# A change to a kernel

A Trainium2 kernel in raw Bass. Each change is traced through the code before it is run; then its result is given, and at the end why.

## The inputs

From the reference program:

~~~python
kernel_name = 'mk_flamingo_gated_d2_seqx_r8_61ada0'
~~~

The reference program's inputs, by name, type and shape:

~~~text
x: float32 [16, 128, 256]
ctx_2048: float32 [16, 128, 256]
mask_BxS2_bf1: bool [16, 128]
g_xattn: float32 [2]
g_ffn: float32 [2]
L0_xattn_ln_w: float32 [256]
L0_xattn_ln_b: float32 [256]
L0_xattn_wq: float32 [2048, 256]
L0_xattn_wq_scale: float32 []
L0_xattn_q_in_scale: float32 [256]
L0_xattn_wqx: float32 [2048, 256]
L0_xattn_wqx_scale: float32 []
L0_xattn_qx_in_scale: float32 [256]
L0_xattn_wk: float32 [1024, 256]
L0_xattn_wk_scale: float32 []
L0_xattn_k_in_scale: float32 [256]
L0_xattn_wv: float32 [1024, 256]
L0_xattn_wv_scale: float32 []
L0_xattn_v_in_scale: float32 [256]
L0_xattn_w_kv_x: float32 [2048, 256]
L0_xattn_qln_w: float32 [128]
L0_xattn_qln_b: float32 [128]
L0_xattn_kln_w: float32 [128]
L0_xattn_kln_b: float32 [128]
L0_xattn_qxln_w: float32 [128]
L0_xattn_qxln_b: float32 [128]
L0_xattn_kxln_w: float32 [128]
L0_xattn_kxln_b: float32 [128]
L0_xattn_wproj: float32 [256, 4096]
L0_xattn_proj_w_scale: float32 []
L0_xattn_proj_in_scale: float32 []
L0_xattn_proj_smooth: float32 [4096]
L0_ffn_gate_w: float32 [16, 256]
L0_ffn_expert_gate_up: float32 [16, 352, 256]
L0_ffn_expert_down: float32 [16, 256, 176]
L0_ffn_shared_gate_up: float32 [1408, 256]
L0_ffn_shared_down: float32 [256, 704]
L0_ffn_shared_gate_vec: float32 [1, 256]
L1_xattn_Wq: float32 [256, 256]
L1_xattn_Wk: float32 [256, 64]
L1_xattn_Wv: float32 [256, 64]
L1_xattn_Wo: float32 [256, 256]
L1_ffn_gate_w: float32 [8, 256]
L1_ffn_w1: float32 [8, 256, 176]
L1_ffn_w2: float32 [8, 176, 256]
L1_ffn_w3: float32 [8, 256, 176]
L1_ffn_sw1: float32 [256, 176]
L1_ffn_sw2: float32 [176, 256]
L1_ffn_sw3: float32 [256, 176]
~~~

## The kernel

This version passes the check below. Parts that the changes do not touch are left out, as marked.

~~~python
from contextlib import ExitStack
import concourse.bass as bass
from concourse import mybir
F32, BF16, F16 = mybir.dt.float32, mybir.dt.bfloat16, mybir.dt.float16
U16, U8 = mybir.dt.uint16, mybir.dt.uint8
ALU = mybir.AluOpType
ACT = mybir.ActivationFunctionType
AX = mybir.AxisListType.X
P = 128
B, S, D = 16, 128, 256
KT = D // P
G, HPG, DH = 8, 2, 128
# ... lines 13 to 104 left out
            sp.dma_start(into, src).then_inc(self.others, 16)
    def split(self, pool):
        nc, r = self.nc, self.r
        pool.wait_ge(self.loaded, 16 * len(self.chunks))
        for i, (stage, (_, high, low)) in enumerate(zip(self.stage, self.chunks)):
            scaled = stage[:]
            nc.gpsimd.tensor_tensor(scaled, scaled, r["ws"][:].broadcast_to(scaled.shape), ALU.mult).then_inc(self.scaled, 1)
            pool.wait_ge(self.scaled, 2 * i + 1)
            nc.gpsimd.tensor_copy(high, scaled).then_inc(self.scaled, 1)
            pool.wait_ge(self.scaled, 2 * i + 2)
            nc.gpsimd.tensor_tensor(low, scaled, high, ALU.subtract)
        pool.wait_ge(self.others, 16 * len(self.loads))
        nc.gpsimd.memset(r["ones16"][:], 1.0)
        nc.gpsimd.tensor_scalar(r["maskneg"][:].rearrange("p b s -> p (b s)"), self.mask, -1.0, 3.0e38, ALU.add, ALU.mult)
def attention0(nc, mem, r):
    SCALE = float(DH) ** -0.5
    w4, wkv, wproj, ctxp, x, ident, vec = r["w4"], r["wkvx"], r["wproj"], r["ctx"], r["x"], r["ident"], r["vecs"]
    with ExitStack() as ctx:
        m = Memory(nc, ctx)
        xst = m.sb("xst", [P, 2, 6], F32)
        xmv = m.sb("xmv", [P, 2, 2], F32)
        xve = m.sb("xve", [P, 2, 1], F32)
        xrs = m.sb("xrs", [P, 2, 1], F32)
        xh = m.sb("xh", [P, D], F32)
        xh2 = m.sb("xh2", [P, D], F32)
        xl = m.sb("xl", [P, KT, S], F32)
        xscaled = m.sb("xscaled", [P, 4, KT, S], BF16)
        xclip = m.sb("xclip", [P, 4, KT, S], F16)
        xq = m.sb("xq", [P, 4, KT, S], F16)
        st = m.sb("st", [P, 6, 6], F32)
        mv = m.sb("mv", [P, 2, 6, 2], F32)
        ve = m.sb("ve", [P, 6], F32)
        negmean = m.sb("negmean", [P, 2], F32)
        rs = m.sb("rs", [P, 2, 6], F32)
        nb = m.sb("nb", [P, 2, 2], F32)
        qn = m.sb("qn", [P, 2, 4, DH], F32)
        kv = m.sb("kv", [P, 8, 4, DH], F32)
        qT = m.sb("qT", [P, 2, 4, S], F32)
        kT = m.sb("kT", [P, 2, 2, S], F32)
        top = m.sb("top", [P, 4], F32)
        ntop = m.sb("ntop", [P, 2, 4], F32)
        prob = m.sb("prob", [P, 2, 4, S], F32)
        total = m.sb("total", [P, 2, 4], F32)
        rtotal = m.sb("rtotal", [P, 4], F32)
        pT = m.sb("pT", [P, 2, 4, S], F32)
        oscaled = m.sb("oscaled", [P, 4, S], BF16)
        oclip = m.sb("oclip", [P, 4, S], F16)
        catq = m.sb("catq", [P, 2, 4, S], F16)
        bq = m.ps("bq", [P, 4, DH], F32)
        bk = m.ps("bk", [P, 4, DH], F32)
        bqT = m.ps("bqT", [P, 4, S], F32)
        bkT = m.ps("bkT", [P, 4, S], F32)
        bS = m.ps("bS", [P, 4, S], F32)
        bP = m.ps("bP", [P, 4, S], F32)
        bO = m.ps("bO", [P, 4, S], F32)
        bY = m.ps("bY", [P, 2, D], F32)
        q_projected, k_projected = m.sem("q_projected"), m.sem("k_projected")
        stats_taken, moments_ready, scales_ready = m.sem("stats_taken"), m.sem("moments_ready"), m.sem("scales_ready")
        ve_ready, rs_ready, negmean_ready = m.sem("ve_ready"), m.sem("rs_ready"), m.sem("negmean_ready")
        q_taken, k_taken = m.sem("q_taken"), m.sem("k_taken")
        q_normed, k_normed = m.sem("q_normed"), m.sem("k_normed")
        q_turned, k_turned = m.sem("q_turned"), m.sem("k_turned")
        qT_ready, kT_ready = m.sem("qT_ready"), m.sem("kT_ready")
        scored, top_found, ntop_ready = m.sem("scored"), m.sem("top_found"), m.sem("ntop_ready")
        exp_done, rtotal_ready, p_normed = m.sem("exp_done"), m.sem("rtotal_ready"), m.sem("p_normed")
        p_last_normed = m.sem("p_last_normed")
        p_turned, pT_ready, o_ready = m.sem("p_turned"), m.sem("pT_ready"), m.sem("o_ready")
        o_taken, o_clipped, cat_ready, projected, y_added = (m.sem("o_taken"), m.sem("o_clipped"), m.sem("cat_ready"),
                                                             m.sem("projected"), m.sem("y_added"))
        x_stats, x_moments, x_ve, x_rs = m.sem("x_stats"), m.sem("x_moments"), m.sem("x_ve"), m.sem("x_rs")
        xh_ready, xh2_ready, x_turned, xl_ready = m.sem("xh_ready"), m.sem("xh2_ready"), m.sem("x_turned"), m.sem("xl_ready")
        waited, pool_waited = m.sem("waited"), m.sem("pool_waited")
        x_scaled, x_clipped, xq_ready = m.sem("x_scaled"), m.sem("x_clipped"), m.sem("xq_ready")
        def n_of(b, off):
            return b * G + off
        def pipeline(eng, step):
            for g in range(G):
                step(0, g, lambda lag, g=g: g >= lag, True)
            with eng.Fori(1, B - 1) as b:
                for g in range(G):
# ... lines 185 to 191 stand in the diff
        @block.tensor
        def _(pe):
            def turn_x(b):
                reach(pe, xl_ready, b)
                pe.wait_ge(xh2_ready, b + 1)
                for k in range(KT):
                    done = nc.tensor.transpose(bY[:, 1, k * P:(k + 1) * P], xh2[:, k * P:(k + 1) * P], ident)
                done.then_inc(x_turned, 1)
            def turn_qk(b, off):
                n, t = n_of(b, off), off % 2
                reach(pe, qT_ready, n)
                pe.wait_ge(q_normed, n + 1)
                for h in range(4):
                    done = nc.tensor.transpose(bqT[:, h, :], qn[:, t, h, :], ident)
                done.then_inc(q_turned, 1)
                reach(pe, kT_ready, n)
                pe.wait_ge(k_normed, n + 1)
                for j in range(2):
                    done = nc.tensor.transpose(bkT[:, j, :], kv[:, off % 8, 2 * j, :], ident)
                done.then_inc(k_turned, 1)
            def project(b, g):
                n = n_of(b, g)
                if g == 0:
                    pe.wait_ge(xq_ready, b + 1)
                reach(pe, q_taken, n)
                for j in range(2):
                    for a in range(KT * 2):
                        k, part = a // 2, a % 2
                        done = nc.tensor.matmul(bq[:, 2 * j:2 * j + 2, :].rearrange("p a b -> p (a b)"),
                                                xq[:, j, k, :], w4[j][part][:, k, g * 256:(g + 1) * 256],
                                                start=(a == 0), stop=(a == 3))
                done.then_inc(q_projected, 1)
                reach(pe, k_taken, n)
                for j in range(2, 4):
                    for a in range(KT * 2):
                        k, part = a // 2, a % 2
                        nc.tensor.matmul(bk[:, j - 2, :], xq[:, j, k, :],
                                         w4[j][part][:, k, g * 128:(g + 1) * 128],
                                         start=(a == 0), stop=(a == 3))
                pairs = [(k, cp, wp) for k in range(KT) for cp, wp in ((0, 0), (0, 1), (1, 0))]
                for a, (k, cp, wp) in enumerate(pairs):
                    done = nc.tensor.matmul(bk[:, 2:4, :].rearrange("p a b -> p (a b)"), ctxp[cp][:, k, b, :],
                                            wkv[wp][:, k, g * 256:(g + 1) * 256],
                                            start=(a == 0), stop=(a == len(pairs) - 1))
                done.then_inc(k_projected, 1)
            def score(b, off):
                n, t = n_of(b, off), off % 2
                reach(pe, exp_done, n)
                pe.wait_ge(qT_ready, n + 1)
                pe.wait_ge(kT_ready, n + 1)
                for h in range(4):
                    done = nc.tensor.matmul(bS[:, h, :], qT[:, t, h, :], kT[:, t, h // HPG, :], start=True, stop=True)
                done.then_inc(scored, 1)
            def turn_p(b, off):
                n, t = n_of(b, off), off % 2
                reach(pe, pT_ready, n)
                pe.wait_ge(p_normed, n + 1)
                pe.wait_ge(p_last_normed, n + 1)
                for h in range(4):
                    done = nc.tensor.transpose(bP[:, h, :], prob[:, t, h, :], ident)
                done.then_inc(p_turned, 1)
            def weigh_v(b, off):
                n, t = n_of(b, off), off % 2
                reach(pe, o_taken, n)
                pe.wait_ge(pT_ready, n + 1)
                for h in range(4):
                    done = nc.tensor.matmul(bO[:, h, :], kv[:, off % 8, 2 * (h // HPG) + 1, :], pT[:, t, h, :],
                                            start=True, stop=True)
                done.then_inc(o_ready, 1)
            def project_out(b, off, more):
                n, t, g = n_of(b, off), off % 2, off % G
                pe.wait_ge(cat_ready, n + 1)
                if g == 0:
                    reach(pe, y_added, b)
                    if more:
                        pe.wait_ge(xl_ready, b + 2)
                for h in range(4):
                    for part in range(2):
                        done = nc.tensor.matmul(bY[:, 0, :], catq[:, t, h, :], wproj[part][:, g, h, :],
                                                start=(g == 0 and h == 0 and part == 0),
# ... lines 272 to 291 stand in the diff
        def _(dve):
            def v(name, i):
                return vec[:, VEC[name][0] + i:VEC[name][0] + i + 1]
            def x_first_stats(b):
                nc.vector.bn_stats(xst[:, 0, :], x[:, b, :]).then_inc(x_stats, 1)
                dve.wait_ge(x_stats, b * 2 + 1)
                dve.sem_inc(waited, 1)
                nc.vector.bn_aggr(xmv[:, 0, :], xst[:, 0, :]).then_inc(x_moments, 1)
            def x_first_norm(b):
                dve.wait_ge(x_rs, b * 2 + 1)
                nc.vector.tensor_scalar(xh[:], x[:, b, :], xmv[:, 0, 0:1], xrs[:, 0, :],
                                        ALU.subtract, ALU.mult).then_inc(xh_ready, 1)
                dve.wait_ge(xh_ready, b + 1)
                nc.vector.bn_stats(xst[:, 1, :], xh[:]).then_inc(x_stats, 1)
                dve.wait_ge(x_stats, b * 2 + 2)
                dve.sem_inc(waited, 1)
                nc.vector.bn_aggr(xmv[:, 1, :], xst[:, 1, :]).then_inc(x_moments, 1)
            def x_second_norm(b):
                dve.wait_ge(x_rs, b * 2 + 2)
                nc.vector.tensor_scalar(xh2[:], xh[:], xmv[:, 1, 0:1], xrs[:, 1, :],
                                        ALU.subtract, ALU.mult).then_inc(xh2_ready, 1)
            def take_x(b):
                reach(dve, x_scaled, b)
                dve.wait_ge(x_turned, b + 1)
                for k in range(KT):
                    done = nc.vector.tensor_scalar(xl[:, k, :], bY[:, 1, k * P:(k + 1) * P], v("ln_w", k), v("ln_b", k),
                                                   ALU.mult, ALU.add)
                done.then_inc(xl_ready, 1)
            def x_clip(b):
                reach(dve, xq_ready, b)
                dve.wait_ge(x_scaled, b + 1)
                nc.vector.tensor_scalar(xclip[:], xscaled[:], FP8_MAX * QS, -FP8_MAX * QS,
                                        ALU.min, ALU.max).then_inc(x_clipped, 1)
            def x_round(b):
                reach(dve, k_projected, n_of(b, 0))
                dve.wait_ge(x_clipped, b + 1)
                nc.vector.tensor_scalar(xq[:].bitcast(U16), xclip[:].bitcast(U16), ROUND, -ROUND,
                                        ALU.add, ALU.add).then_inc(xq_ready, 1)
            def q_stats(b, off):
                n, t = n_of(b, off), off % 2
                reach(dve, moments_ready, n)
                dve.wait_ge(q_taken, n + 1)
                for h in range(4):
                    nc.vector.bn_stats(st[:, h, :], qn[:, t, h, :])
            def k_stats(b, off):
                n = n_of(b, off)
                dve.wait_ge(k_taken, n + 1)
                nc.vector.bn_stats(st[:, 4, :], kv[:, off % 8, 0, :])
                nc.vector.bn_stats(st[:, 5, :], kv[:, off % 8, 2, :]).then_inc(stats_taken, 1)
            def moments(b, off):
                n, t = n_of(b, off), off % 2
                dve.wait_ge(stats_taken, n + 1)
                dve.sem_inc(waited, 1)
                for h in range(6):
                    done = nc.vector.bn_aggr(mv[:, t, h, :], st[:, h, :])
                done.then_inc(moments_ready, 1)
            def norm_q(b, off):
                n, t = n_of(b, off), off % 2
                dve.wait_ge(rs_ready, n + 1)
                for h in range(4):
                    done = nc.vector.tensor_scalar(qn[:, t, h, :], qn[:, t, h, :], mv[:, t, h, 0:1],
                                                   rs[:, t, h:h + 1], ALU.subtract, ALU.mult)
                done.then_inc(q_normed, 1)
            def invert_total(b, off):
                n, t = n_of(b, off), off % 2
                reach(dve, p_normed, n)
                reach(dve, p_last_normed, n)
                dve.wait_ge(exp_done, n + 1)
                nc.vector.reciprocal(rtotal[:], total[:, t, :]).then_inc(rtotal_ready, 1)
            def norm_p(b, off):
                n, t = n_of(b, off), off % 2
                dve.wait_ge(rtotal_ready, n + 1)
                for h in range(3):
                    done = nc.vector.tensor_scalar(prob[:, t, h, :], prob[:, t, h, :], rtotal[:, h:h + 1], None, ALU.mult)
                done.then_inc(p_normed, 1)
            def find_top(b, off):
                n, t = n_of(b, off), off % 2
                reach(dve, ntop_ready, n)
                dve.wait_ge(scored, n + 1)
                nc.vector.tensor_reduce(top[:], bS[:], AX, ALU.max).then_inc(top_found, 1)
            def negate_top(b, off):
                n, t = n_of(b, off), off % 2
                dve.wait_ge(top_found, n + 1)
                nc.vector.tensor_scalar(ntop[:, t, :], top[:], -SCALE, None, ALU.mult).then_inc(ntop_ready, 1)
            def smooth_out(b, off):
                n, g = n_of(b, off), off % G
                reach(dve, o_clipped, n)
                dve.wait_ge(o_ready, n + 1)
                smooth = r["rsmooth"][:, 4 * g:4 * g + 4].unsqueeze(2).broadcast_to([P, 4, S])
                nc.vector.tensor_tensor(oscaled[:], bO[:], smooth, ALU.mult).then_inc(o_taken, 1)
            def clip_out(b, off):
                n = n_of(b, off)
                reach(dve, cat_ready, n)
                dve.wait_ge(o_taken, n + 1)
                nc.vector.tensor_scalar(oclip[:], oscaled[:], FP8_MAX * QS, -FP8_MAX * QS,
                                        ALU.min, ALU.max).then_inc(o_clipped, 1)
            def round_out(b, off):
                n, t = n_of(b, off), off % 2
                reach(dve, projected, n - 1)
                dve.wait_ge(o_clipped, n + 1)
                nc.vector.tensor_scalar(catq[:, t].bitcast(U16), oclip[:].bitcast(U16), ROUND, -ROUND,
                                        ALU.add, ALU.add).then_inc(cat_ready, 1)
            def add_y(b):
                dve.wait_ge(projected, n_of(b, G))
# ... lines 396 to 437 stand in the diff
            take_x(0)
            x_clip(0)
            pipeline(dve, step)
        @block.gpsimd
        def _(pool):
            def x_scales(b, i):
                pool.wait_ge(x_moments, b * 2 + i + 1)
                nc.gpsimd.tensor_tensor(xve[:, i, :], xmv[:, i, 1:2], r["eps"][:, 0:1], ALU.add).then_inc(x_ve, 1)
                pool.wait_ge(x_ve, b * 2 + i + 1)
                nc.gpsimd.tensor_tensor(xrs[:, i, :], xve[:, i, :], r["half"][:, 0:1], ALU.pow).then_inc(x_rs, 1)
            def scales(b, off):
                n, t = n_of(b, off), off % 2
                pool.wait_ge(moments_ready, n + 1)
                nc.gpsimd.tensor_tensor(ve[:], mv[:, t, :, 1], r["eps"][:, 0:6], ALU.add).then_inc(ve_ready, 1)
                nc.gpsimd.tensor_scalar(negmean[:], mv[:, t, 4:6, 0], -1.0, None, ALU.mult).then_inc(negmean_ready, 1)
                pool.wait_ge(ve_ready, n + 1)
                nc.gpsimd.tensor_tensor(rs[:, t, :], ve[:], r["half"][:, 0:6], ALU.pow).then_inc(rs_ready, 1)
                pool.wait_ge(negmean_ready, n + 1)
                pool.wait_ge(rs_ready, n + 1)
                nc.gpsimd.tensor_tensor(nb[:, t, :], negmean[:], rs[:, t, 4:6], ALU.mult).then_inc(scales_ready, 1)
                pool.wait_ge(scales_ready, n + 1)
                pool.sem_inc(pool_waited, 1)
                for j in range(2):
                    key = kv[:, off % 8, 2 * j, :]
                    done = nc.gpsimd.tensor_scalar(key, key, rs[:, t, 4 + j:5 + j], nb[:, t, j:j + 1], ALU.mult, ALU.add)
                done.then_inc(k_normed, 1)
            def norm_p_last(b, off):
                n, t = n_of(b, off), off % 2
                pool.wait_ge(rtotal_ready, n + 1)
                pool.sem_inc(pool_waited, 1)
# ... lines 468 to 475 stand in the diff
                    x_scales(b + 1, 0)
                if more and g == 3:
                    x_scales(b + 1, 1)
            x_scales(0, 0)
            x_scales(0, 1)
            pipeline(pool, step)
        @block.scalar
        def _(act):
            def v(name, i):
                return vec[:, VEC[name][0] + i:VEC[name][0] + i + 1]
            def x_scale(b):
                reach(act, x_clipped, b)
                act.wait_ge(xl_ready, b + 1)
                for j in range(4):
                    for k in range(KT):
                        done = nc.scalar.activation(xscaled[:, j, k, :], xl[:, k, :], ACT.Copy,
                                                    scale=r["rin"][:, 2 * j + k:2 * j + k + 1])
                done.then_inc(x_scaled, 1)
            def take_qk(b, off):
                n, t = n_of(b, off), off % 2
                reach(act, scored, n - 1)
                act.wait_ge(q_turned, n + 1)
                for j, name in enumerate(("qln", "qxln")):
                    done = nc.scalar.activation(qT[:, t, 2 * j:2 * j + 2, :], bqT[:, 2 * j:2 * j + 2, :], ACT.Identity,
                                                bias=v(name, 1), scale=v(name, 0))
                done.then_inc(qT_ready, 1)
                act.wait_ge(k_turned, n + 1)
                for j, name in enumerate(("kln", "kxln")):
                    done = nc.scalar.activation(kT[:, t, j, :], bkT[:, j, :], ACT.Identity,
                                                bias=v(name, 1), scale=v(name, 0))
                done.then_inc(kT_ready, 1)
            def take_pT(b, off):
                n, t = n_of(b, off), off % 2
                reach(act, o_ready, n - 1)
                act.wait_ge(p_turned, n + 1)
                nc.scalar.copy(pT[:, t], bP[:]).then_inc(pT_ready, 1)
            def take_raw(b, g):
                n, t = n_of(b, g), g % 2
                reach(act, q_turned, n - 1)
                act.wait_ge(q_projected, n + 1)
                nc.scalar.copy(qn[:, t], bq[:]).then_inc(q_taken, 1)
                reach(act, o_ready, n - 7)
                act.wait_ge(k_projected, n + 1)
                nc.scalar.copy(kv[:, g % 8], bk[:]).then_inc(k_taken, 1)
            def exponents(b, off):
                n, t = n_of(b, off), off % 2
                reach(act, p_turned, n - 1)
                act.wait_ge(ntop_ready, n + 1)
                for h in range(4):
                    done = nc.scalar.activation(prob[:, t, h, :], bS[:, h, :], ACT.Exp, bias=ntop[:, t, h:h + 1],
# ... lines 526 to 537 stand in the diff
                    x_scale(b + 1)
            x_scale(0)
            pipeline(act, step)
        ctx_block.close()
        m.clear_sems(r['spent'])
def normalise(nc, r, tag, route=None, chunks=(), load_more=None):
    x, xT, ident = r["x"], r["xT"], r["ident"]
    RING, STAGE, EARLY = 4, 1024, 6
    of_pool = [q for q in range(len(chunks)) if q % 5 == 0 and q > 0]
    of_dve = [q for q in range(len(chunks)) if q not in of_pool]
    with ExitStack() as ctx:
        m = Memory(nc, ctx)
        if chunks:
            stage = [m.sb(f"{tag}_stage{i}", [P, STAGE], F32) for i in range(RING)]
            pool_stage = m.sb(f"{tag}_pool_stage", [P, STAGE], F32)
            loaded = [m.sem(f"{tag}_loaded{i}") for i in range(RING)]
            pool_loaded, pool_scaled, pool_low = (m.sem(f"{tag}_{n}") for n in ("ploaded", "pscaled", "plow"))
            w_high, w_low = m.sem(f"{tag}_whigh"), m.sem(f"{tag}_wlow")
        def staged(q):
            n = chunks[q][0].shape[-1]
            if q in of_pool:
                return pool_stage[:, 0:n], pool_loaded, 16 * (of_pool.index(q) + 1)
            k = of_dve.index(q)
            return stage[k % RING][:, 0:n], loaded[k % RING], 16 * (k // RING + 1)
        st = m.sb(f"{tag}_st", [P, B, 6], F32)
        mv = m.sb(f"{tag}_mv", [P, B, 2], F32)
        ve = m.sb(f"{tag}_ve", [P, B], F32)
        rs = m.sb(f"{tag}_rs", [P, B], F32)
        xn = m.sb(f"{tag}_xn", [P, 2, 2, D], F32)
        bx = [m.ps(f"{tag}_bx{i}", [P, KT, 2, S], F32) for i in range(2)]
        stats, moments, ve_ready, rs_ready = (m.sem(f"{tag}_{n}") for n in ("stats", "moments", "ve", "rs"))
        normed, turned, high_ready, low_ready = (m.sem(f"{tag}_{n}") for n in ("normed", "turned", "high", "low"))
        PAIRS = B // 2
        if route:
            E, K, NE = route["experts"], route["picks"], route["columns"]
            NL = route["logits"]
            W = E + 8 - K
            gw = route["gate_w"]
            bl = [m.ps(f"{tag}_bl{i}", [P, 2, NL], F32) for i in range(2)]
            bc = [m.ps(f"{tag}_bc{i}", [3 * NE, B // 2, S], BF16) for i in range(2)]
            logit = m.sb(f"{tag}_logit", [P, B, NL], F32)
            top = m.sb(f"{tag}_top", [P, B], F32)
            shifted = m.sb(f"{tag}_shifted", [P, B, NL], F32)
            ex = m.sb(f"{tag}_ex", [P, B, NL], F32)
            den = m.sb(f"{tag}_den", [P, B, NL], F32)
            total = m.sb(f"{tag}_total", [P, 3, B], F32)
            score = m.sb(f"{tag}_score", [P, B, W], F32)
            best = m.sb(f"{tag}_best", [P, B, 8], F32)
            rest = m.sb(f"{tag}_rest", [P, B, W], F32)
            cw = m.sb(f"{tag}_cw", [P, B, NE], F32)
            left = m.sb(f"{tag}_left", [P, 2, B, NE], F32)
            parts = m.sb(f"{tag}_parts", [P, B, 3, NE], BF16)
            logits_ready, logits_taken, ex_ready, r_step = (m.sem(f"{tag}_{n}") for n in ("logits", "ltaken", "ex", "rstep"))
            cw_ready, cw_turned, shifted_ready = (m.sem(f"{tag}_{n}") for n in ("cwready", "cwturned", "shiftedr"))
        block = ctx.enter_context(nc.Block())
        def over_pairs(eng, first, second):
            def two(i):
                for u in range(2):
                    first(i * 2 + u, u)
                    if u or not isinstance(i, int):
                        second(i * 2 + u - 1, 1 - u)
            peeled(eng, PAIRS // 2, two)
            second(PAIRS - 1, 1)
        @block.sync
        def _(sp):
            if load_more:
                load_more(sp)
            for q, (src, _, _) in enumerate(chunks):
                into, sem, _ = staged(q)
                if q in of_pool:
                    reach(sp, pool_low, of_pool.index(q))
                else:
                    reach(sp, w_low, of_dve.index(q) - RING + 1)
                sp.dma_start(into, src).then_inc(sem, 16)
        @block.gpsimd
        def _(pool):
            pool.wait_ge(moments, 1)
            nc.gpsimd.tensor_tensor(ve[:], mv[:, :, 1], r["eps16"][:], ALU.add).then_inc(ve_ready, 1)
            pool.wait_ge(ve_ready, 1)
            nc.gpsimd.tensor_tensor(rs[:], ve[:], r["half"][:, 0:16], ALU.pow).then_inc(rs_ready, 1)
# ... lines 618 to 682 left out
        def _(dve):
# ... lines 684 to 726 left out
            nc.vector.memset(score[:], -1.0)
            if route["softmax"]:
# ... lines 729 to 735 left out
                nc.vector.tensor_tensor(score[:, :, 0:E], ex[:, :, 0:E], over(total[:, 1, :], E), ALU.mult)
                then(nc.vector.tensor_scalar(den[:, :, E:NL], ex[:, :, E:NL], 1.0, None, ALU.add))
                then(nc.vector.reciprocal(cw[:, :, E:NL], den[:, :, E:NL]))
            else:
# ... lines 740 to 743 left out
                then(nc.vector.reciprocal(score[:, :, 0:E], den[:]))
            for b in range(B):
                done = nc.vector.max(best[:, b, :], score[:, b, 0:E])
            then(done)
            then(nc.vector.memset(best[:, :, K:8], -1.0))
            for b in range(B):
                done = nc.vector.match_replace(rest[:, b, :], best[:, b, :], score[:, b, :], 0.0)
            then(done)
            then(nc.vector.tensor_tensor(cw[:, :, 0:E], score[:, :, 0:E], rest[:, :, 0:E], ALU.subtract))
# ... lines 753 to 783 left out
        down_done, y_added, stored = (m.sem(f"{tag}_{n}") for n in ("down", "yadded", "stored"))
# ... lines 785 to 881 left out
def attention1(nc, r, w_next, split_next):
# ... lines 883 to 888 left out
    with ExitStack() as ctx:
# ... lines 890 to 908 left out
        bY = m.ps("l1_bY", [P, 2, D], F32)
# ... lines 910 to 915 left out
        def pipeline(eng, step):
            def batch(b, u, live_of, more):
                for c in range(NCH):
                    step(b, u, c, live_of(c), more)
# ... lines 920 to 933 left out
        def _(pe):
# ... lines 935 to 950 left out
            def score(b, u, c):
                n = n_of(b, c)
                if c == 0:
                    pe.wait_ge(s["kblock_ready"], b + 1)
                reach(pe, s["sc_ready"], n - 1)
                nc.tensor.matmul(bS[c % 2][:].rearrange("p a b -> p (a b)"), qk[:, u, c // 2, :],
                                 kblock[:, u, c // 2, 4 * (c % 2):4 * (c % 2) + 4, :].rearrange("p a b -> p (a b)"),
                                 start=True, stop=False)
                neg = r["maskneg"][0:1, b, :].unsqueeze(1).broadcast_to([1, 4, S])
                nc.tensor.matmul(bS[c % 2][:], r["ones16"][0:1, :], neg, start=False, stop=True).then_inc(s["scored"], 1)
            def weigh_v(b, u, c):
                n, t, g = n_of(b, c), c % 2, c % NCH
                pe.wait_ge(s["pT_ready"], n + 1)
                if g == 0:
                    reach(pe, s["on_ready"], b)
                for h in range(4):
                    at = (4 * g + h) * DH1
                    done = nc.tensor.matmul(bO[:, at:at + DH1], pT[:, t, h, :],
                                            vv[:, u if c >= 0 else 1 - u, g * DH1:(g + 1) * DH1], start=True, stop=True)
                done.then_inc(s["o_ready"], 1)
            def turn_p(b, c):
                n, t = n_of(b, c), c % 2
                reach(pe, s["pT_ready"], n - 1)
                pe.wait_ge(s["exp_done"], n + 1)
                for h in range(4):
                    done = nc.tensor.transpose(bP[t][:, h, :], prob[:, t, h, :], ident)
                done.then_inc(s["p_turned"], 1)
            def step(b, u, c, live, more):
                if live(0):
                    score(b, u, c)
                if live(3):
                    weigh_v(b, u, c - 3)
                if live(2):
                    turn_p(b, c - 2)
                if more and c == 0:
                    project_qk(b + 1)
                if more and c == 1:
# ... lines 988 to 1003 left out
        def _(act):
# ... lines 1005 to 1008 left out
            def take_pT(b, c):
                n, t = n_of(b, c), c % 2
                reach(act, s["o_ready"], n - 1)
                act.wait_ge(s["p_turned"], n + 1)
                nc.scalar.copy(pT[:, t], bP[t][:]).then_inc(s["pT_ready"], 1)
            def exponents(b, u, c):
                n, t = n_of(b, c), c % 2
                reach(act, s["p_turned"], n - 1)
                act.wait_ge(s["ntop_ready"], n + 1)
                if c == 0:
                    reach(act, s["rtotal_ready"], b - 1)
                for h in range(4):
                    done = nc.scalar.activation(prob[:, t, h, :], sc[:, t, h, :], ACT.Exp, bias=ntop[:, t, h:h + 1],
                                                accum_out=total[:, u, 4 * c + h:4 * c + h + 1])
                done.then_inc(s["exp_done"], 1)
            def step(b, u, c, live, more):
                if more and c == 1:
                    take_qk(b + 1, 1 - u)
                if live(2):
                    take_pT(b, c - 2)
                if live(0):
                    exponents(b, u, c)
# ... lines 1031 to 1036 left out
        def _(dve):
# ... lines 1038 to 1048 left out
            def find_top(b, c):
                n, t = n_of(b, c), c % 2
                dve.wait_ge(s["sc_ready"], n + 1)
                nc.vector.tensor_reduce(top[:], sc[:, t], AX, ALU.max).then_inc(s["top_found"], 1)
                dve.wait_ge(s["top_found"], n + 1)
                nc.vector.tensor_scalar(ntop[:, t, :], top[:], -1.0, None, ALU.mult).then_inc(s["ntop_ready"], 1)
# ... lines 1055 to 1062 left out
            def step(b, u, c, live, more):
# ... lines 1064 to 1071 left out
                if more and c == 3:
# ... lines 1073 to 1077 left out
                if live(0):
                    find_top(b, c)
# ... lines 1080 to 1340 left out
~~~

## The check

Each version is built for the chip and then run in the instruction-level simulator with its race detector on. The run must end, and the outputs must be finite and agree with the reference within bounds. A version can fail by a data race, a semaphore race, a deadlock, NaN or inf, wrong values, a read of memory that it has not written, or a refusal by the build. The simulator fills memory that was never written with NaN and refuses most reads of bytes that still belong to an earlier tile.

## Change 1, to the kernel above

~~~diff
--- before.py
+++ after.py
@@ -185,7 +185,7 @@
                     step(b, g, lambda lag: True, True)
             for g in range(G):
                 step(B - 1, g, lambda lag: True, False)
-            for g in range(6):
+            for g in range(7):
                 step(B, g, lambda lag, g=g: g < lag, False)
         ctx_block = ExitStack()
         block = ctx_block.enter_context(nc.Block())
@@ -272,20 +272,20 @@
                                                 stop=(g == G - 1 and h == 3 and part == 1))
                 done.then_inc(projected, 1)
             def step(b, g, live, more):
-                if live(3):
-                    score(b, g - 3)
                 if live(4):
-                    turn_p(b, g - 4)
+                    score(b, g - 4)
+                if live(7):
+                    project_out(b, g - 7, more)
+                if more and g == 6:
+                    turn_x(b + 1)
+                if live(5):
+                    turn_p(b, g - 5)
+                if live(6):
+                    weigh_v(b, g - 6)
                 if live(2):
                     turn_qk(b, g - 2)
-                if live(6):
-                    project_out(b, g - 6, more)
-                if more and g == 5:
-                    turn_x(b + 1)
                 if live(0):
                     project(b, g)
-                if live(5):
-                    weigh_v(b, g - 5)
             turn_x(0)
             pipeline(pe, step)
         @block.vector
@@ -396,42 +396,42 @@
                 nc.vector.scalar_tensor_tensor(out=x[:, b, :], in0=bY[:, 0, :], scalar=r["gate"][:, 0:1],
                                                in1=x[:, b, :], op0=ALU.mult, op1=ALU.add).then_inc(y_added, 1)
             def step(b, g, live, more):
-                if live(4):
-                    invert_total(b, g - 4)
+                if live(5):
+                    invert_total(b, g - 5)
                 if live(0) and g == 0:
                     x_round(b)
+                if live(5):
+                    norm_p(b, g - 5)
                 if live(4):
-                    norm_p(b, g - 4)
+                    find_top(b, g - 4)
                 if live(2):
                     norm_q(b, g - 2)
-                if live(3):
-                    find_top(b, g - 3)
-                if more and g == 5:
-                    take_x(b + 1)
-                if live(6) and g == 5:
-                    add_y(b - 1)
-                if live(1):
-                    q_stats(b, g - 1)
-                if live(3):
-                    negate_top(b, g - 3)
-                if live(1):
-                    k_stats(b, g - 1)
+                if live(4):
+                    negate_top(b, g - 4)
                 if more and g == 2:
                     x_first_stats(b + 1)
                 if live(1):
+                    q_stats(b, g - 1)
+                if live(7) and g == 6:
+                    add_y(b - 1)
+                if more and g == 6:
+                    take_x(b + 1)
+                if live(1):
+                    k_stats(b, g - 1)
+                if live(1):
                     moments(b, g - 1)
-                if live(5):
-                    smooth_out(b, g - 5)
+                if live(6):
+                    smooth_out(b, g - 6)
                 if more and g == 3:
                     x_first_norm(b + 1)
-                if live(5):
-                    clip_out(b, g - 5)
                 if more and g == 4:
                     x_second_norm(b + 1)
+                if live(6):
+                    clip_out(b, g - 6)
                 if more and g == 7:
                     x_clip(b + 1)
-                if live(5):
-                    round_out(b, g - 5)
+                if live(6):
+                    round_out(b, g - 6)
             x_first_stats(0)
             x_first_norm(0)
             x_second_norm(0)
@@ -468,8 +468,8 @@
                 nc.gpsimd.tensor_scalar(prob[:, t, 3, :], prob[:, t, 3, :], rtotal[:, 3:4], None,
                                         ALU.mult).then_inc(p_last_normed, 1)
             def step(b, g, live, more):
-                if live(4):
-                    norm_p_last(b, g - 4)
+                if live(5):
+                    norm_p_last(b, g - 5)
                 if live(1):
                     scales(b, g - 1)
                 if more and g == 2:
@@ -526,12 +526,12 @@
                                                 scale=SCALE, accum_out=total[:, t, h:h + 1])
                 done.then_inc(exp_done, 1)
             def step(b, g, live, more):
+                if live(4):
+                    exponents(b, g - 4)
+                if live(5):
+                    take_pT(b, g - 5)
                 if live(2):
                     take_qk(b, g - 2)
-                if live(4):
-                    take_pT(b, g - 4)
-                if live(3):
-                    exponents(b, g - 3)
                 if live(0):
                     take_raw(b, g)
                 if more and g == 6:
~~~

### Trace

1. The diff, hunk by hunk.
- Pipeline tail: `range(6)` becomes `range(7)` for the drain steps at b = B.
- PE step: score lag 3→4, turn_p 4→5, weigh_v 5→6, project_out 6→7, turn_x from g == 5 to g == 6, all reordered. Touches bS, bP, bO, bqT, bkT and bY (both halves).
- DVE step: invert_total and norm_p 4→5, find_top and negate_top 3→4, smooth/clip/round_out 5→6. take_x moves to g == 6 and add_y to `live(7) and g == 6`, with add_y now ahead of take_x. x_first_stats, x_second_norm and clip_out change places.
- Pool step: norm_p_last 4→5 (prob, rtotal).
- ACT step: exponents 3→4, take_pT 4→5, reordered ahead of take_qk.

2. Drain count. The deepest lag is 7. In the tail, `g < lag` keeps project_out live for g = 0..6, which covers off = -7..-1, the last seven groups of batch 15. In the prologue, project_out first runs at g = 7 as project_out(0,0). Seven steps are exactly enough.

3. Does any cycle of waits arise inside a flat step i? PE opens with score(i-4). It needs exp_done ≥ i-4, from exponents(i-5) at ACT step i-1, and qT_ready and kT_ready ≥ i-3, from take_qk(i-4) at ACT step i-2. project_out(i-7) needs cat_ready from round_out(i-7), at DVE step i-1. DVE opens with invert_total(i-5), needing exponents(i-5) at ACT step i-1, then norm_p. Pool norm_p_last(i-5) needs that rtotal. turn_p(i-5) needs both norms and take_pT(i-6) at ACT step i-1. weigh_v(i-6) needs pT_ready i-5 and o_taken i-6, both from step i-1. turn_qk(i-2) needs norm_q, which DVE reaches after find_top; find_top needs only score, PE's first entry. ACT's exponents(i-4) needs negate_top on DVE, which follows norm_q, whose rs_ready comes from pool step i-1. No cycle.

4. Are the two-deep buffers still safe with longer lags?
- qT/kT: take_qk(n) has `reach(act, scored, n - 1)`, so score(n-2) is done. At step i this asks for score(i-4), which PE issues first.
- prob/total: exponents(n) has `reach(act, p_turned, n - 1)`. turn_p(n-2) followed norm_p(n-2), which followed the reciprocal that read total.
- pT: `reach(act, o_ready, n - 1)`.
- ntop: find_top(n) needs score(n), which waits exp_done ≥ n, so exponents(n-2) is over.
- catq: `reach(dve, projected, n - 1)`.

Each window rests on a semaphore rather than on the lag.

5. kv is eight deep. weigh_v(n) now runs at step n+6. take_raw(n+8) waits o_ready ≥ n+1, exactly weigh_v(n), from two steps earlier. Slot reuse closes on `reach(act, o_ready, n - 7)`.

6. The single-slot banks bS, bP, bO, bqT, bkT each have a PE-side reach on the consumer: exp_done, pT_ready, o_taken, qT_ready, kT_ready. find_top and exponents both read bS, but exponents waits ntop_ready, after find_top. No overlap there.

7. The x path. x_second_norm(b+1) at g = 4 gives xh2_ready b+2, and turn_x(b+1) comes at PE g = 6. x_scale(b+1) sits at ACT g = 6 and waits xl_ready from take_x at DVE g = 6; x_clip follows at g = 7. project_out(b,0) is at g = 7 and waits xl_ready b+2 and y_added b, both given at DVE g = 6. In the prologue, project_out(0,0) wants xl_ready 2, from take_x(0) and take_x(1). No hang.

8. bY deserves separate treatment. `bY = m.ps("bY", [P, 2, D], F32)` is 2·256·4 = 2048 bytes per partition, one whole bank's worth. project_out writes bY[:, 0], turn_x writes bY[:, 1], add_y reads bY[:, 0], take_x reads bY[:, 1]. The Trainium skill's PSUM page says two engines may not touch one bank × quadrant at once, even at disjoint columns; hardware does not arbitrate, and the collision gives an error and wrong data.

9. Before the change, at g = 5: PE ran project_out(b,-1), then turn_x(b+1); DVE ran take_x(b+1), then add_y(b-1). take_x has `dve.wait_ge(x_turned, b + 1)`, so when add_y read the bank, turn_x was complete. PE's next write, project_out(b,0), waited on both y_added and xl_ready. The bank had one user at a time.

10. After the change, take b = 1, g = 6, flat step 14.
- PE: project_out(1,-1) is group n = 7, bringing projected to 8. Then turn_x(2): `reach(pe, xl_ready, b)` asks for xl_ready 2, given by take_x(1) back in batch 0. `pe.wait_ge(xh2_ready, b + 1)` asks for 3, given by x_second_norm(2) at DVE g = 4. Neither concerns add_y(0).
- DVE: add_y(0) waits projected ≥ n_of(0, 8) = 8, then reads bY[:, 0, :]. take_x(2), the one carrying the x_turned wait, comes after it.

11. Does something else order add_y(0) with turn_x(2)? turn_x has only those two waits, with no y_added. `reach(pe, y_added, b)` stands in project_out at g == 0, one PE step later at g = 7. On the DVE side, what precedes add_y at step 14 is invert_total, norm_p, find_top(10), norm_q(12), negate_top and q_stats(13). find_top needs score(10), issued before turn_x. norm_q and q_stats need pool and ACT work from step 13. None of these depends on PE work after turn_x; turn_p, which follows it, is first needed by smooth_out, later than add_y. So the two are unordered both ways: once projected hits 8, DVE may read the bank while PE issues two transposes into it.

12. Would it also spoil values by flags? The transposes may clear written-bits over the bank, but the batch's accumulation group has stopped and add_y reads data, which clearing leaves alone. The next group begins with start at head 0. The byte ranges are disjoint, so the failure is the bank conflict rather than arithmetic.

13. Remaining moves: x_first_stats ahead of q_stats writes only xst and xmv, and bn_aggr on xst follows its x_stats wait. Nothing further.

14. Weighing: waits close and buffers hold, with no deadlock. The one fault is the swap of add_y and take_x, which removes the x_turned wait that kept turn_x's writes off the bank add_y reads. It recurs for b = 1 to 14, and both sides are released by nearly the same event. The forecast is a PSUM bank conflict reported by the race detector; the residual doubt is whether disjoint columns of a bank are reported.

Verdict before the run: it fails with a data race (chance of passing: 10 in 100).

### Result

The version failed with a data race.

~~~text
PsumBankConflict: PSUM bank conflict (core 0): DVE READ(bY) and the earlier PE WRITE(bY) both use PSUM bank 7, partitions 0-31, and nothing orders them: the earlier instruction is PE instruction #562 and engine DVE is only synchronized with PE instructions through #560.
Prior Instruction I-999 :  PE Matmult out=[dt.float32@bY_set+384:[[512, 128], [1, 128]]] in=[dt.float32@ident_set:[[128, 128], [1, 128]], dt.float32@xh2_set+128:[[256, 128], [1, 128]]] start_tensor_calc=True stop_tensor_calc=True is_transpose=True tile_size=(128, 128) tile_position=(0, 0)  update:S[x_turned]++1
Current Instruction I-2417 : DVE TensorScalarPtr out=[dt.float32@x_set:R[DVE_tmp_2415][[4096, 128], [1, 256]]] in=[dt.float32@bY_set:[[512, 128], [1, 256]], dt.float32@gate_set:[[4, 128], [1, 1]], dt.float32@x_set:R[DVE_tmp_2415][[4096, 128], [1, 256]]] op0=AluOpType.mult reverse0=False op1=AluOpType.add reverse1=False apply_transpose=False is_tensor_scalar_addr=False is_scalar_tensor_tensor=True is_tensor_tensor_scan=False negate_second_output=False  update:S[y_added]++1
~~~

## Trying a fix

Steps 10 and 11 found it: I-2417 is `add_y` reading `bY`, I-999 (PE #562) the second transpose of `turn_x` at `bY_set+384`, while DVE is synchronized only through #560. A repair must put the `x_turned` wait ahead of that read.

~~~diff
--- before.py
+++ after.py
@@ -413,8 +413,8 @@
                 if live(1):
                     q_stats(b, g - 1)
+                if more and g == 6:
+                    take_x(b + 1)
                 if live(7) and g == 6:
                     add_y(b - 1)
-                if more and g == 6:
-                    take_x(b + 1)
                 if live(1):
                     k_stats(b, g - 1)
~~~

`take_x(b + 1)` again waits for `turn_x(b + 1)`, so `add_y` finds PE off the bank, and `project_out(b, 0)` still waits for both readers. The earlier wait cannot close a cycle: `turn_x` needs `xh2_ready` from g == 4 and the preceding `project_out` needs `round_out` from g == 5. In the last batch no `turn_x` runs. No count or space changes; the remaining risk is a second fault in the deeper pipeline that this one hid. Chance of passing: 93 in 100.

The patched version passed the check.

The run confirms that the order of `take_x` and `add_y` was the cause; it passed in the simulator, and the patched version was not run on a chip. The patch cures the fault by a real order, at the cost of the change's `add_y`-first order. The try says that a repair must put the `x_turned` wait ahead of the read, but that is not the only way: a wait in `turn_x(b + 1)` for the `y_added` of `add_y(b - 1)`, ahead of the transposes, would order the two the other way and keep `add_y` first. That version was not run. The longer lags stay. `attention1` has a `bY` of the same shape, but its uses are left out.

## Why change 1 failed

The deciding rule is from the Trainium skill's PSUM page: a TensorE write and a VectorE read of one bank and quadrant must be ordered, even at disjoint columns. Before the change, `dve.wait_ge(x_turned, b + 1)` in `take_x`, called ahead of `add_y`, supplied that order at g == 5.

A chip can be harmed whenever the two accesses overlap in time, which nothing in the failing version prevents: that page gives such an overlap as measured, with an error and mostly wrong reads. Not run on a chip here.

The trace in hindsight. The forecast was right. Steps 9 to 11 decided it, and they hold: step 9 found the `x_turned` wait that had shielded `add_y`, step 10 followed b = 1, flat step 14, and step 11 sought another order and found none.

The result settles the doubt in step 14: disjoint columns of one bank are reported. The pass of the patched version, which differs from the failing one only in this swap, bears out in the simulator the closing of steps 2 to 7 and 13. Readings of `reach` rest on a body left out.

To carry over. When a software pipeline's calls are reordered on one engine, list for each PSUM bank shared by two uses the waits that the earlier call supplied to the later one. Disjoint columns do not separate the accesses of any two of TensorE, VectorE and ScalarE to the same bank and quadrant; they must be ordered, in either direction.
